# A change to a kernel

A Trainium2 kernel in raw Bass. Each change is traced through the code before it is run; then its result is given, and at the end why.

## The inputs

From the reference program:

~~~python
kernel_name = 'mk_decoder_postln_d1_seqx_r2_21c912'
~~~

The reference program's inputs, by name, type and shape:

~~~text
x: float32 [4, 2048, 512]
ctx_1024: float32 [4, 154, 512]
mask_Bx1x1xS2_ik0: int32 [4, 1, 1, 154]
L0_attn_W_qk: float32 [512, 512]
L0_attn_W_v: float32 [512, 512]
L0_attn_alibi_slope: float32 [1]
L0_xattn_Wv: float32 [512, 512]
L0_xattn_Wk: float32 [512, 512]
L0_xattn_Wq: float32 [512, 512]
L0_xattn_Wo: float32 [512, 512]
L0_ffn_Wv: float32 [512, 512]
L0_ffn_bv: float32 [512]
L0_ffn_Wg: float32 [8, 512]
L0_ffn_bg: float32 [8]
L0_ffn_Wp: float32 [8, 8, 512]
L0_ffn_alpha: float32 []
L0_ffn_g_r: float32 [8]
L0_ffn_b_r: float32 [8]
L0_ffn_g_c: float32 [8]
L0_ffn_b_c: float32 [8]
L0_ffn_W1: float32 [8, 32, 512]
L0_ffn_b1: float32 [8, 32]
L0_ffn_W2: float32 [8, 512, 32]
L0_ffn_b2: float32 [8, 512]
~~~

## The kernel

This version passes the check below. Parts that the changes do not touch are left out, as marked.

~~~python
from contextlib import ExitStack
import concourse.bass as bass
from concourse import mybir
P = 128
B, S, D = 4, 2048, 512
C = D // P
NT = S // P
CTX = 154
CREM = CTX - P
Q = 32
HEADS, DH = 16, 32
E, INNER, PV = 8, 32, 8
EPS = 1e-5
GW = E + E * PV + E * INNER
# ... lines 15 to 17 left out
FROM_ONE = 1
# ... lines 19 to 25 left out
def product(pe, out, left, right, start, stop, skip=False):
    (lh, ll), (rh, rl) = left, right
    pe.matmul(out, ll, rh, start=start, stop=False, skip_group_check=skip)
    pe.matmul(out, lh, rl, start=False, stop=False, skip_group_check=skip)
    return pe.matmul(out, lh, rh, start=False, stop=stop, skip_group_check=skip)
class Chain:
    def __init__(self, engine, sem, per_pass, before=0):
        self.engine, self.sem, self.per_pass, self.n, self.before = engine, sem, per_pass, 0, before
# ... lines 34 to 37 left out
class Weight:
    def __init__(self, nc, scope, name, dram):
        rows, n = dram.shape
        self.chunks, self.dram = rows // P, dram
        self.taken = self.chunks + (name == "w2")
        shape = [P, self.chunks, n]
        self.high = scope.enter_context(nc.sbuf_tensor(f"post_{name}_hi", shape, F32R))
        with ExitStack() as first:
            self.whole = first.enter_context(nc.sbuf_tensor(f"post_{name}", shape, F32))
        self.low = scope.enter_context(nc.sbuf_tensor(f"post_{name}_lo", shape, F32R))
        self.pair = self.high, self.low
# ... lines 49 to 53 left out
    def take_high(self, act, c):
        act.wait_ge(self.loaded, 16)
        act.activation(self.high[:, c, :], self.whole[:, c, :], ACT.Copy).then_inc(self.high_taken, 1)
    def take_low(self, dve, c):
        dve.wait_ge(self.high_taken, c + 1)
        dve.tensor_tensor(self.low[:, c, :], self.whole[:, c, :], self.high[:, c, :].bitcast(F32),
                          ALU.subtract).then_inc(self.low_taken, 1)
    def low_rows_into_high(self, dve, c, rows):
        dve.wait_ge(self.low_taken, self.chunks)
        dve.tensor_copy(self.high[rows, c, :], self.low[rows, c, :].bitcast(F32)).then_inc(self.low_taken, 1)
    def wait_split(self, pe):
        pe.wait_ge(self.low_taken, self.taken)
class TurnedRows:
    def __init__(self, nc, scope, dram):
        self.dram = dram
        self.tiles = [scope.enter_context(nc.sbuf_tensor(f"post_x1T_{part}", [P, 16, C, Q], F32R)) for part in ("hi", "lo")]
        self.landed = scope.enter_context(nc.semaphore("p_x1T_in"))
        self.rows_stored = [scope.enter_context(nc.semaphore(f"a_stored{i}")) for i in range(2)]
        self.stored = [scope.enter_context(nc.semaphore(f"a_x1T_stored{i}")) for i in range(2)]
    def load(self, sp, g):
        for part in range(2):
            tiles = self.dram[part][bass.ds(g, 1)].rearrange("g j t (a k) n -> j k (g t a) n", a=4)
            for j in range(4):
                sp.dma_start(self.tiles[part][Q * j:Q * j + Q].bitcast(F32).rearrange("k m c n -> k m (c n)"), tiles[j]) \
                  .then_inc(self.landed, 16)
def attention_part(nc, xT, ident, ready, turned, ctx, fold, x_rows, xT_tiles, wqk_d, wvT_d, slope_d, x1_d):
    NCH = [(i + 4) // 4 for i in range(NT)]
    CUM = [sum(NCH[:i]) for i in range(NT + 1)]
    ROWS = CUM[NT]
    def scored(i, k):
        last, single = NCH[i] - 1, i % 4 == 0 and i > 0
        start = 512 * k - (P if single and k == last else 0)
        end = min(512 * (k + 1) - (P if single and k == last - 1 else 0), (i + 1) * P)
        return start, end - start
    def step(name, *at, ahead=False):
        return (name, ahead, *at)
    def weighted(i, between):
        n = NCH[i]
        steps = [step("pT", i, 0)] + between[0]
        for k in range(n):
            steps += [step("pT", i, k + 1)] * (k + 1 < n) + [step("pv", i, k)]
            steps += [step("out", i)] * (k == n - 1)
            steps += between[1] if k == 0 else between[2] if k == n - 2 else []
        return steps + between[3]
    LEAD = 3
    PAIRS = (NT - 2) // 2
    def loop_steps(more):
        def turn(i):
            return [step("xt", i)] * (i >= 0)
        def high(i):
# ... lines 104 to 127 stand in the diff
        between[2] = [*high(NT - 2), *between[2], *low(NT - 2)]
# ... lines 129 to 137 stand in the diff
        before = sum(KINDS[other] * len(uses[ring][other]) for other in list(KINDS)[:list(KINDS).index(kind)])
        count = len(uses[ring][kind])
        n = before + uses[ring][kind].index(key)
        if KINDS[kind] == 1:
            return n // per
        assert count % 2 == 0
        return i * (count // per) + n // per
    def bank_of(ring, kind, key):
        return position(ring, kind, 0, key) % 2
    with ExitStack() as scope:
        def sb(name, shape, dt=F32):
            return scope.enter_context(nc.sbuf_tensor("attn_" + name, shape, dt))
        def sem(name):
            return scope.enter_context(nc.semaphore(name))
        def split(name, shape):
            return sb(name + "_hi", shape, F32R), sb(name + "_lo", shape, F32R)
        NB = B * CTX
        with ExitStack() as early:
            def early_sb(name, shape, dt=F32):
                return early.enter_context(nc.sbuf_tensor("ctx_" + name, shape, dt))
            ctx_sb = early_sb("ctx", [P, C, NB])
            ctx_wk = early_sb("wk", [P, C, D])
            ctx_wv = early_sb("wv", [P, C, D])
            ctx_kT = early_sb("kT_all", [P, B, C, CTX])
            ctx_vm = early_sb("vm_all", [P, B, D])
            ctx_vr = early_sb("vr_all", [P, B, C, P])
            mask_in = early_sb("mask_in", [1, B, CTX], I32)
            mask_row = early_sb("mask_row", [1, B, CTX])
            folded = early_sb("folded", [P, C, GW])
            fold_bv = early_sb("fold_bv", [P, C])
            fold_bg = early_sb("fold_bg", [1, GW])
        v = split("v", [P, NT, D])
        wqk = split("wqk", [P, C, D])
        wv = split("wv", [P, C, D])
# ... lines 172 to 182 stand in the diff
        row_sum = sb("row_sum", [P, 2])
        inv_sum = sb("inv_sum", [P, 1])
        stats = sb("stats", [P, 6])
        moments = sb("moments", [P, 2])
        spread = sb("spread", [P, 1])
        rstd = sb("rstd", [P, 1])
        minus_half = sb("minus_half", [P, 1])
        eps = sb("eps", [P, 1])
        unused = sb("unused", [P, 4])
        scores = [scope.enter_context(nc.psum_tensor(f"scores{i}", [P, 512], F32)) for i in range(4)]
        trp = [scope.enter_context(nc.psum_tensor(f"a_trp{i}", [P, 512], F32)) for i in range(2)]
        mmp = [scope.enter_context(nc.psum_tensor(f"a_mmp{i}", [P, 512], F32)) for i in range(2)]
        bank = scores + trp + mmp
# ... lines 196 to 213 left out
        x_in_full = [sem(f"a_x_in_full{i}") for i in range(2)]
        xT_hi = sem("a_xT_hi")
        xT_lo = sem("a_xT_lo")
        res_full = [sem(f"a_res_full{i}") for i in range(2)]
        stored, x1T_stored, x1T_d = turned.rows_stored, turned.stored, turned.dram
        tr_full = sem("a_tr_full")
        tr_hi = sem("a_tr_hi")
# ... lines 221 to 226 stand in the diff
        s_free = sem("a_s_free")
        max_ready = sem("a_max_ready")
        exp_done = sem("a_exp_done")
        pv_done = sem("a_pv_done")
        moments_ready = sem("a_moments_ready")
        spread_ready = sem("a_spread_ready")
        rstd_ready = sem("a_rstd_ready")
# ... lines 234 to 236 left out
        x1T_ready = sem("a_x1T_ready")
# ... lines 238 to 240 left out
        def iterations(engine, body):
            body("first", 0, 0)
            with engine.Fori(0, B - 1) as i:
                body("loop", i, i)
            body("last", B - 1, 0)
        def taken(engine, ring, kind, i, key):
            k = bank_of(ring, kind, key)
            engine.wait_ge((tr_free if ring == "tr" else mm_free)[k], position(ring, kind, i, key, 2) + FROM_ONE)
            return (trp if ring == "tr" else mmp)[k]
        def out_of_bank(engine, ring, kind, i, key):
            k = bank_of(ring, kind, key)
            engine.wait_ge((tr_free if ring == "tr" else mm_free)[k], position(ring, kind, i, key, 2) + (FROM_ONE + 1))
        stage = [probs[i][:].rearrange("p (c n) -> p c n", c=C) for i in range(2)]
        @block.sync
        def _(sp):
# ... lines 256 to 268 left out
            with sp.Fori(0, B) as b:
                for j in range(NT):
                    sp.wait_ge(xT_lo, b * NT + (FROM_ONE + max(j - 1, 0)))
                    sp.dma_start(x_in[j % 2][:], xT_tiles[bass.ds(b * NT + j, 1)].rearrange("a p n -> p (a n)")) \
                      .then_inc(x_in_full[j % 2], 16)
            sp.wait_ge(s_full, B * ROWS + FROM_ONE)
            sp.wait_ge(v_full, B * NT)
            ready[0].load(sp)
            for k in range(2):
                sp.wait_ge(x1T_stored[k], 32 * (4 // 2) + 16)
            turned.load(sp, 0)
# ... lines 280 to 282 left out
        def _(pool):
            pool.memset(ctx_vr[:], 0.0).then_inc(c_preset, 1)
            pool.memset(ident[:], 0.0).then_inc(constants, 1)
            pool.wait_ge(constants, 1)
            pool.affine_select(out=ident[:], in_=ident[:], compare_op=ALU.not_equal, fill=1.0, base=0,
# ... lines 288 to 292 left out
            pool.tensor_scalar(bias[:], bias[:], slope[:, 0:1], None, ALU.mult).then_inc(constants, 1)
# ... lines 294 to 302 left out
            pool.wait_ge(c_mask_made, 1)
            pool.dma_start(ctx["mask_d"].rearrange("(a b) n -> a b n", a=1), mask_row[:]).then_inc(c_stored, 16)
            pool.wait_ge(c_k_kept, 8)
            pool.dma_start(ctx["kT_d"].rearrange("b p n -> p b n"), ctx_kT[:].rearrange("p b c n -> p b (c n)")) \
                .then_inc(c_stored, 16)
            pool.wait_ge(c_v_kept, B)
# ... lines 309 to 314 stand in the diff
                for i in range(NT + 1):
                    if i < NT:
                        pool.wait_ge(stored[i % 2], 16 * (b * (NT // 2) + i // 2) + 16)
                        if i > 1:
                            pool.wait_ge(x1t_ready, b * NT + i - 1)
                        pool.sem_inc(passed, 1)
                        pool.dma_start(res[i % 2][:], x_rows[bass.ds(b * NT + i, 1)].rearrange("a p n -> p (a n)")) \
                            .then_inc(res_full[i % 2], 16)
                    if i > 0:
                        pool.wait_ge(moments_ready, b * NT + i)
# ... lines 325 to 340 stand in the diff
            pe.wait_ge(fold_loaded, 64)
            for h in range(C):
                for d in range(C):
                    mm = pe.matmul(bank[4 + h][:, 0:GW], stage[0][:, d, h * P:(h + 1) * P], stage[1][:, d, 0:GW],
                                   start=(d == 0), stop=(d == C - 1))
                mm.then_inc(fold_full, 1)
            for d in range(C):
                mm = pe.matmul(bank[3][0:1, 0:GW], fold_bv[:, d:d + 1], stage[1][:, d, 0:GW],
                               start=(d == 0), stop=(d == C - 1))
            mm.then_inc(fold_full, 1)
            pe.wait_ge(c_loaded, 32)
            for c in range(C):
                for pair in range(2):
                    if (c, pair) == (1, 1):
                        pe.wait_ge(fold_kept, C + 1)
                    for e in range(C):
                        mm = pe.matmul(bank[2 * c + pair][:, 0:2 * CTX], ctx_wk[:, e, c * P:(c + 1) * P],
                                       ctx_sb[:, e, pair * 2 * CTX:(pair + 1) * 2 * CTX],
                                       start=(e == 0), stop=(e == C - 1))
                    mm.then_inc(c_k_full, 1)
            pe.wait_ge(c_wv_loaded, 16)
            for b in range(B):
                for part, at, n in ((0, b * CTX, P), (1, b * CTX + P, CREM)):
                    pe.wait_ge(c_k_kept, b + 4 * part + 1)
                    for e in range(C):
                        mm = pe.matmul(bank[b + 4 * part][0:n, :], ctx_sb[:, e, at:at + n], ctx_wv[:, e, :],
                                       start=(e == 0), stop=(e == C - 1))
                mm.then_inc(c_v_full, 1)
            pe.wait_ge(weight_lo, 1)
            pe.wait_ge(constants, 2)
            for free in (s_full, pv_done):
                pe.sem_inc(free, FROM_ONE)
            def body(kind, batch, n):
                for key in PLANS[kind]:
                    what, ahead, i, *part = key
# ... lines 376 to 401 stand in the diff
                        pe.wait_ge(exp_done, b * NT + i + 1)
                        out = taken(pe, "tr", kind, n, key)
                        for t in range(min(4, i + 1 - 4 * k)):
                            at = (4 * k + t) * P
                            last = pe.transpose(out[:, t * P:(t + 1) * P], probs[i % 2][:, at:at + P], ident[:])
                        last.then_inc(tr_full, 1)
                    elif what == "pv":
                        if k == 0:
                            out_pv = taken(pe, "mm", kind, n, key)
                            if i > 0:
                                out_of_bank(pe, "mm", kind, n, ("v", False, i))
                        out_of_bank(pe, "tr", kind, n, ("pT", False, i, k))
                        for t in range(min(4, i + 1 - 4 * k)):
                            last = product(pe, out_pv[:], [h[:, t * P:(t + 1) * P] for h in pT[(CUM[i] + k) % 2]],
                                           [h[:, 4 * k + t, :] for h in v], 4 * k + t == 0, 4 * k + t == i)
                        last.then_inc(pv_done, 1)
                    elif what == "v":
                        if kind == "first":
                            pe.wait_ge(weight_lo, 2)
                        pe.wait_ge(xT_lo, b * NT + (FROM_ONE + i + 1))
                        out = taken(pe, "mm", kind, n, key)
                        for c in range(C):
                            last = product(pe, out[:], [t[:, c, i * P:(i + 1) * P] for t in xT],
# ... lines 425 to 431 stand in the diff
        def _(act):
            for h in range(C):
                act.wait_ge(fold_full, h + 1)
                act.activation(folded[:, h, :], bank[4 + h][:, 0:GW], ACT.Copy).then_inc(fold_kept, 1)
            for c in range(C):
                for pair in range(2):
                    act.wait_ge(c_k_full, 2 * c + pair + 1)
                    act.activation(ctx_kT[:, 2 * pair:2 * pair + 2, c, :],
                                   bank[2 * c + pair][:, 0:2 * CTX].rearrange("p (b n) -> p b n", b=2),
                                   ACT.Copy).then_inc(c_k_kept, 1)
            for w, pair in enumerate((wqk, wv)):
                act.wait_ge(weight_in, 16 * (w + 1))
                act.activation(pair[0][:], stage[w], ACT.Copy).then_inc(weight_hi, 1)
            def body(kind, batch, n):
                for key in PLANS[kind]:
                    what, ahead, i, *part = key
                    b = batch + 1 if ahead else batch
                    if what == "xT":
                        act.wait_ge(x_in_full[i % 2], 16 * (b * (NT // 2) + i // 2 + 1))
                        act.wait_ge(s_full, b * ROWS + FROM_ONE)
                        act.activation(xT[0][:, :, i * P:(i + 1) * P], x_in[i % 2][:].rearrange("p (c n) -> p c n", c=C),
                                       ACT.Copy).then_inc(xT_hi, 1)
                    elif what == "v":
                        if kind == "first":
                            act.wait_ge(c_stored, 96)
# ... lines 457 to 469 stand in the diff
                        act.wait_ge(pv_done, b * ROWS + (FROM_ONE + max(m - 1, 0)))
                        act.wait_ge(tr_full, position("tr", kind, n, key) + 1)
                        w = min(512, (i + 1) * P - k * 512)
                        act.activation(pT[m % 2][0][:, 0:w], trp[bank_of("tr", kind, key)][:, 0:w], ACT.Copy) \
# ... lines 474 to 479 stand in the diff
                        ready[0].take_high(act, i)
                    elif what == "exps":
                        act.wait_ge(max_ready, b * NT + i + 1)
                        act.activation(probs[i % 2][:, 0:(i + 1) * P], probs[i % 2][:, 0:(i + 1) * P], ACT.Exp,
                                       bias=neg_max[:, i % 2:i % 2 + 1],
                                       accum_out=row_sum[:, i % 2:i % 2 + 1]).then_inc(exp_done, 1)
            iterations(act, body)
        @block.vector
        def _(dve):
            dve.sem_inc(xT_lo, FROM_ONE)
# ... lines 490 to 492 left out
            for w, pair in enumerate((wqk, wv)):
                dve.wait_ge(weight_hi, w + 1)
                dve.tensor_tensor(pair[1][:], stage[w], pair[0][:].bitcast(F32), ALU.subtract).then_inc(weight_lo, 1)
            dve.wait_ge(weight_lo, 2)
            dve.wait_ge(c_mask_loaded, 16)
            dve.tensor_scalar(mask_row[:], mask_in[:], 0, NEG, ALU.is_equal, ALU.mult).then_inc(c_mask_made, 1)
            dve.wait_ge(c_preset, 1)
            for b in range(B):
# ... lines 501 to 503 left out
                for r in range(4):
                    last = dve.tensor_copy(ctx_vr[32 * r:32 * r + CREM, b, :, r * DH:(r + 1) * DH], src[:, :, r, :])
                last.then_inc(c_v_kept, 1)
            dve.wait_ge(c_k_kept, 8)
            dve.wait_ge(c_v_kept, B)
            for free in (*tr_free, *mm_free, s_free):
                dve.sem_inc(free, FROM_ONE)
            def body(kind, batch, n):
                chain = Chain(dve, chain_sem, NT * 2)
                if kind != "first":
                    dve.wait_ge(constants, 7)
                for key in PLANS[kind]:
                    what, ahead, i, *part = key
                    b = batch + 1 if ahead else batch
                    r = res[i % 2]
                    if what == "xT":
                        dve.wait_ge(xT_hi, b * NT + i + 1)
                        dve.tensor_tensor(xT[1][:, :, i * P:(i + 1) * P],
                                          x_in[i % 2][:].rearrange("p (c n) -> p c n", c=C),
                                          xT[0][:, :, i * P:(i + 1) * P].bitcast(F32), ALU.subtract).then_inc(xT_lo, 1)
                    elif what == "v":
                        k = bank_of("mm", kind, key)
# ... lines 526 to 536 stand in the diff
                        w = min(512, (i + 1) * P - part[0] * 512)
                        dve.wait_ge(tr_hi, position("tr", kind, n, key) + 1)
                        dve.tensor_tensor(pT_lo[:, 0:w], trp[k][:, 0:w], pT_hi[:, 0:w].bitcast(F32),
                                          ALU.subtract).then_inc(tr_free[k], 1)
                    elif what == "scores":
                        k = part[0]
                        start, w = scored(i, k)
                        at = S - (i + 1) * P + start
                        dve.wait_ge(s_full, b * ROWS + (FROM_ONE + CUM[i] + k + 1))
                        dve.sem_inc(passed, 1)
                        dve.tensor_tensor_reduce(probs[i % 2][:, start:start + w], scores[k][:, 0:w],
                                                 bias[:, at:at + w], 1.0, CUT, ALU.add, ALU.max,
                                                 chunk_max[:, k:k + 1]).then_inc(s_free, 1)
                        if k == NCH[i] - 1:
                            dve.wait_ge(s_free, b * ROWS + (FROM_ONE + CUM[i + 1]))
                            dve.tensor_reduce(neg_max[:, i % 2:i % 2 + 1], chunk_max[:, 0:NCH[i]], X, ALU.max,
                                              negate=True).then_inc(max_ready, 1)
                    elif what == "out":
                        k = bank_of("mm", kind, ("pv", False, i, 0))
                        chain.link(dve.reciprocal(inv_sum[:], row_sum[:, i % 2:i % 2 + 1]), b)
                        dve.wait_ge(res_full[i % 2], 16 * (b * (NT // 2) + i // 2 + 1))
                        dve.wait_ge(pv_done, b * ROWS + (FROM_ONE + CUM[i + 1]))
                        dve.scalar_tensor_tensor(r[:], mmp[k][:], inv_sum[:, 0:1], r[:],
                                                 ALU.mult, ALU.add).then_inc(mm_free[k], 1)
                        out_of_bank(dve, "mm", kind, n, ("pv", False, i, 0))
# ... lines 562 to 566 left out
                    elif what == "x1":
                        dve.wait_ge(rstd_ready, b * NT + i + 1)
                        dve.tensor_scalar(r[:], r[:], moments[:, 0:1], rstd[:, 0:1],
                                          ALU.subtract, ALU.mult).then_inc(x1_ready, 1)
                    elif what == "xt":
                        dve.wait_ge(x1_ready, b * NT + i + 1)
                        dve.wait_ge(x1T_stored[i % 2], 32 * (b * (NT // 2) + i // 2) + 16)
                        blocks = x1T_out[i % 2][1][:].bitcast(F32)
                        dve.transpose(blocks.rearrange("p j c n -> p c j n"),
                                      r[:].rearrange("p (c j n) -> p c j n", c=C, j=4)).then_inc(x1t_ready, 1)
                    elif what == "xl":
                        dve.wait_ge(x1T_hi_ready, b * NT + i + 1)
                        high, low = x1T_out[i % 2]
                        dve.tensor_tensor(low[:], low[:].bitcast(F32), high[:].bitcast(F32),
                                          ALU.subtract).then_inc(x1T_ready, 1)
                assert chain.n in (0, chain.per_pass)
            iterations(dve, body)
def post_part(nc, ident, ready, turned, wg_d, w2_d, x1_d, kT_d, vm_d, vr_d, mask_d, bg_d, alpha_d, gain_d, shift_d, out_d):
# ... lines 585 to 588 left out
    TR = T * P
    KINDS = {"Q": 1, "QAW": 1, "QAM": 1, "QAMF": G - 3, "AMF": 1, "MF": 1, "F": 1}
    SCHEDULE = """
        pT.0.0 pT.0.1 xq.3 norm.1 qe.3 ranks pT.0.2 scores.2 values wo.0 gate_exp exps.2.0 wa.0 wo.1 exps.2.1 wa.1 res.0 split.0
        pT.1.0 pT.1.1 wo.2 norm.2 res.1 weigh pT.1.2 x2.0 scores.3 wa.2 wo.3 x2.1 exps.3.0 inv.0 pv.0 wa.3 exps.3.1 om.0 oT.0
        pT.2.0 pT.2.1 yv.0 norm.3 res.2 res.3 rows pT.2.2 x2.2 hT.0 scores.4 x2T.0 yw.0 ye.0 x2.3 exps.4.0 exps.4.1 split.1
        pT.3.0 pT.3.1 gate.0 norm.4 ga.0 ys.0 yv.1 pT.3.2 hT.1 scores.5 x2T.1 yw.1 ye.1 y.0 inv.1 pv.1 exps.5.0 exps.5.1 om.1 oT.1
        pT.4.0 pT.4.1 yv.2 norm.5 ys.1 hT.2 pT.4.2 scores.6 x2T.2 yw.2 ye.2 y.1 gate.1 exps.6.0 ga.1 exps.6.1
        pT.5.0 pT.5.1 yv.3 norm.6 ys.2 hT.3 pT.5.2 scores.7 x2T.3 yw.3 ye.3 y.2 inv.2 pv.2 exps.7.0 exps.7.1 om.2 oT.2 split.2
# ... lines 598 to 600 left out
    LAST = {
# ... lines 602 to 612 left out
    APART = ("MF", "F")
    FILL = """
# ... lines 615 to 629 left out
    def plan(kind):
        steps = [step for step in LAST.get(kind, FILL if kind in ("QAW", "QAM") else SCHEDULE).split()
# ... lines 632 to 636 left out
    PLANS = {kind: plan(kind) for kind in KINDS}
    uses = {ring: {kind: [s for s in plan if s[0] in names and not (s[0] == "yv" and kind in APART)]
# ... lines 639 to 643 left out
    def position(ring, kind, i, key, per=1):
        n, count = before_kind(ring, kind) + uses[ring][kind].index(key), len(uses[ring][kind])
        if KINDS[kind] == 1:
            return n // per
        assert count % per == 0
        return i * (count // per) + n // per
    def bank_of(ring, kind, key):
        return (before_kind(ring, kind) + uses[ring][kind].index(key)) % 2
# ... lines 652 to 655 left out
    with ExitStack() as scope:
        def sb(name, shape, dt=F32):
            return scope.enter_context(nc.sbuf_tensor("post_" + name, shape, dt))
        def sem(name):
            return scope.enter_context(nc.semaphore("p_" + name))
        def split(name, shape):
            return sb(name + "_hi", shape, F32R), sb(name + "_lo", shape, F32R)
# ... lines 663 to 665 left out
        x1T, x1T_in = turned.tiles, turned.landed
# ... lines 667 to 673 left out
        qT = sb("qT", [P, C, TR])
        probs = [sb(f"probs{i}", [P, HALF, CTX]) for i in range(2)]
        probs_end = [sb(f"probs_end{i}", [P, HALF, 32]) for i in range(2)]
        pT = sb("pT", [P, 5, TR])
# ... lines 678 to 692 left out
        before = sb("before", [P, E, E])
# ... lines 694 to 729 left out
        scores = scope.enter_context(nc.psum_tensor("p_scores", [P, 4, 512], F32))
        trp = [scope.enter_context(nc.psum_tensor(f"p_trp{i}", [P, 512], F32)) for i in range(2)]
        mmp = [scope.enter_context(nc.psum_tensor(f"p_mmp{i}", [P, 512], F32)) for i in range(2)]
# ... lines 733 to 740 left out
        tr_full = sem("tr_full")
        tr_hi = sem("tr_hi")
        tr_free = [sem(f"tr_free{i}") for i in range(2)]
        mm_full = sem("mm_full")
        mm_free = [sem(f"mm_free{i}") for i in range(2)]
# ... lines 746 to 784 left out
        def high_taken(engine, kind, i, *key):
            engine.wait_ge(tr_hi, position("hi", kind, i, key) + 1)
        def product_out(engine, kind, i, *key):
            k, n = bank_use("mm", kind, i, *key)
            engine.wait_ge(mm_free[k], n + 1)
# ... lines 790 to 799 left out
        def _(sp):
# ... lines 801 to 808 left out
            def load_keys(g):
                b = g // (NT // T)
                sp.dma_start(mask_row[:], mask_d[bass.ds(b, 1)].broadcast_to([P, CTX])).then_inc(keys_in, 16)
                sp.dma_start(kT[:].rearrange("p c n -> p (c n)"),
                             kT_d[bass.ds(b, 1)].rearrange("a p n -> p (a n)")).then_inc(keys_in, 16)
            def load_values(g):
                b = g // (NT // T)
                sp.dma_start(vm[:], vm_d[bass.ds(b, 1)].rearrange("a p n -> p (a n)")).then_inc(values_in, 16)
# ... lines 817 to 838 left out
            for k in range(2):
                sp.wait_ge(turned.rows_stored[k], 16 * B * NT // 2 + 16)
                sp.wait_ge(turned.stored[k], 32 * B * NT // 2 + 16)
# ... lines 842 to 848 left out
        def _(pool):
# ... lines 850 to 865 left out
            for c in range(C):
                square_part = ready[2].whole[:, c, c * P:(c + 1) * P]
                pool.tensor_tensor(square_part, square_part, ident[:], ALU.add).then_inc(identity_added, 1)
            def body(kind, q, a, m, f, i):
                for what, *at in PLANS[kind]:
                    t = at[0] if at else 0
                    if what == "norm":
# ... lines 873 to 875 left out
                        pool.tensor_tensor(probs_end[k][:, :, 0:CREM], probs[k][:, :, P:CTX],
                                           ones[:].unsqueeze(2).broadcast_to([P, HALF, CREM]),
                                           ALU.mult).then_inc(probs_ready, 1)
# ... lines 879 to 901 left out
                    elif what == "weigh":
# ... lines 903 to 905 left out
                        pool.tensor_tensor(h, h, half_w[:].unsqueeze(3).broadcast_to([P, T, E, INNER]),
                                           ALU.mult).then_inc(hid_ready, 1)
# ... lines 908 to 932 left out
        def _(pe):
            def body(kind, q, a, m, f, i):
                def tr_bank(*key):
                    k, n = bank_use("tr", kind, i, *key)
                    pe.wait_ge(tr_free[k], n)
                    return trp[k]
                def mm_bank(*key):
                    k, n = bank_use("mm", kind, i, *key)
                    pe.wait_ge(mm_free[k], n)
                    return mmp[k]
                def tr_out(*key):
                    k, n = bank_use("tr", kind, i, *key)
                    pe.wait_ge(tr_free[k], n + 1)
                def turn(src, chunks, *key):
                    out = tr_bank(*key)
                    for c in range(chunks):
                        last = pe.transpose(out[:, c * P:(c + 1) * P], src[:, c * P:(c + 1) * P], ident[:])
                    last.then_inc(tr_full, 1)
# ... lines 951 to 954 left out
                for what, *numbers in PLANS[kind]:
                    at, *part = numbers or (0,)
                    if what == "xq":
# ... lines 958 to 960 left out
                        for c in range(C):
                            last = product(pe, out[:], [h[:, c, at * P:(at + 1) * P] for h in wq],
                                           [h[:, :, c, :] for h in x1T], c == 0, c == C - 1)
                        last.then_inc(mm_full, 1)
                    elif what == "scores":
# ... lines 966 to 972 left out
                        for t2 in range(2):
                            t = 2 * pair + t2
                            for r in range(4):
                                rows = slice(32 * r, 32 * r + 32)
                                last = pe.matmul(scores[:, r, t2 * CTX:(t2 + 1) * CTX],
                                                 qT[rows, c, t * P:(t + 1) * P], kT[rows, c, :],
                                                 start=True, stop=True, skip_group_check=True)
                        last.then_inc(s_full, 1)
                    elif what == "pT":
# ... lines 982 to 987 left out
                        if k < 2:
                            for r in range(4):
                                last = pe.transpose(out[:, r * P:(r + 1) * P], probs[at % 2][:, 4 * k + r, 0:P], ident[:])
                        else:
                            ends = probs_end[at % 2][:].rearrange("p j n -> p (j n)")
                            for t2 in range(2):
                                last = pe.transpose(out[:, t2 * P:(t2 + 1) * P], ends[:, t2 * P:(t2 + 1) * P], ident[:])
                        last.then_inc(tr_full, 1)
                    elif what == "inv":
                        pe.wait_ge(inv_spread, a * NH + 2 * at + 2)
                        out = tr_bank(what, at)
                        for t in range(T):
                            heads = inv_wide[:, (2 * at + t // 2) % 4, t % 2].rearrange("p r n -> p (r n)")
                            last = pe.transpose(out[:, t * P:(t + 1) * P], heads, ident[:])
                        last.then_inc(tr_full, 1)
                    elif what == "pv":
                        if at == 0:
                            pe.wait_ge(values_in, 32 * (a + 1))
                        turned = dict(bank_use("tr", kind, i, "pT", 2 * at + 1, k) for k in range(3))
                        for k, n in turned.items():
                            pe.wait_ge(tr_free[k], n + 1)
# ... lines 1009 to 1015 left out
                    elif what == "wo":
# ... lines 1017 to 1019 left out
                        for c in range(C):
                            last = product(pe, out[:], [h[:, c, at * P:(at + 1) * P] for h in oT], [h[:, c, :] for h in wo],
                                           c == 0, c == C - 1)
                        last.then_inc(mm_full, 1)
                    elif what == "x2T":
                        pe.wait_ge(x2_ready, m * T + (FROM_ONE + at + 1))
                        turn(x2[:, at, :], C, what, at)
                    elif what == "gate":
                        tr_out("x2T", at)
                        out = mm_bank(what, at)
                        for c in range(C):
                            last = product(pe, out[:, 0:GW], [h[:, c, :] for h in x2T[at]], [h[:, c, :] for h in wg],
                                           c == 0, c == C - 1)
                        last.then_inc(mm_full, 1)
# ... lines 1034 to 1046 left out
                    elif what == "yw":
# ... lines 1048 to 1051 left out
                        last = pe.matmul(out, hT[at % 2][0][:, 2, :], w2[0][:, 2, :], start=False, stop=True)
                        if kind in APART:
                            last.then_inc(y_full, 1)
                        else:
                            last.then_inc(mm_full, 1)
            iterations(pe, body)
        @block.scalar
        def _(act):
            def body(kind, q, a, m, f, i):
                def high(out, chunks, *key):
                    k, n = use("tr", kind, i, *key)
                    act.wait_ge(tr_full, n + 1)
                    act.activation(out, trp[k][:, 0:chunks * P].rearrange("p (c n) -> p c n", c=chunks),
                                   ACT.Copy).then_inc(tr_hi, 1)
# ... lines 1066 to 1069 left out
                if kind == "QAM":
                    act.wait_ge(small_in, 64)
                    act.activation(alpha[:], alpha[:], ACT.Tanh, scale=0.5).then_inc(alpha_tanh, 1)
                for what, *numbers in PLANS[kind]:
                    at, *part = numbers or (0,)
                    if what == "pT":
                        k, u = use("tr", kind, i, what, at, *part)
                        act.wait_ge(tr_full, u + 1)
                        pair = at % 2
                        if part[0] < 2:
                            t = 2 * pair + part[0]
                            act.activation(pT[:, 0:4, t * P:(t + 1) * P],
                                           trp[k][:].rearrange("p (r n) -> p r n", r=4), ACT.Copy).then_inc(tr_free[k], 1)
                        else:
                            act.activation(pT[:, 4, 2 * pair * P:(2 * pair + 2) * P], trp[k][:, 0:2 * P], ACT.Copy) \
                               .then_inc(tr_free[k], 1)
# ... lines 1086 to 1089 left out
                    elif what == "exps":
                        g = q if at < 2 else a
                        act.wait_ge(s_out, g * NH + at + 1)
                        for j in range(4 * part[0], 4 * part[0] + 4):
                            head = probs[at % 2][:, j, :]
                            act.activation(head, head, ACT.Exp, bias=shift[:, at % 2, j:j + 1],
                                           scale=float(DH) ** -0.5,
# ... lines 1097 to 1100 left out
                    elif what == "x2":
                        act.wait_ge(offset_a_ready, m * T + at + 1)
                        act.activation(x2[:, at, :], x2[:, at, :], ACT.Identity, bias=offset_a[:, at:at + 1],
                                       scale=rstd_a[:, at:at + 1]).then_inc(x2_ready, 1)
# ... lines 1105 to 1138 left out
        def _(dve):
            def body(kind, q, a, m, f, i):
# ... lines 1141 to 1150 left out
                def low(out, hi, chunks, what, at):
                    k, _ = use("tr", kind, i, what, at)
                    high_taken(dve, kind, i, what, at)
                    dve.tensor_tensor(out, trp[k][:, 0:chunks * P].rearrange("p (c n) -> p c n", c=chunks),
                                      hi.bitcast(F32), ALU.subtract).then_inc(tr_free[k], 1)
# ... lines 1156 to 1303 left out
def build(nc, a):
    def scratch(name, shape, dt=F32):
        return nc.dram_tensor(name, shape, dt, kind="Internal").ap()
# ... lines 1307 to 1315 left out
    with ExitStack() as scope:
        ident = scope.enter_context(nc.sbuf_tensor("ident", [P, P], F32))
        with ExitStack() as first:
            xT = [first.enter_context(nc.sbuf_tensor(f"attn_xT_{part}", [P, C, S], F32R)) for part in ("hi", "lo")]
        ready = [Weight(nc, scope, name, a[key]) for name, key in
                 (("wq", "xattn_wqT"), ("wo", "xattn_woT"), ("wv", "ffn_wvT"))]
        turned = TurnedRows(nc, scope, [scratch(f"x1T_{part}", [B * NT // 4, 4, 4, P, P]) for part in ("hi", "lo")])
# ... lines 1323 to 1367 left out
~~~

## The check

Each version is built for the chip and then run in the instruction-level simulator with its race detector on. The run must end, and the outputs must be finite and agree with the reference within bounds. A version can fail by a data race, a semaphore race, a deadlock, NaN or inf, wrong values, a read of memory that it has not written, or a refusal by the build. The simulator fills memory that was never written with NaN and refuses most reads of bytes that still belong to an earlier tile.

## Change 1, to the kernel above

~~~diff
--- before.py
+++ after.py
@@ -104,24 +104,31 @@
             return [step("xh", i)] * (i >= 0)
         def low(i):
             return [step("xl", i)] * (i >= 0)
+        def value(*at):
+            return [step("v", i) for i in at]
+        def query(h, i):
+            return [step("q", (i + 1) // 2, h)]
         steps = []
         for i in range(NT):
             steps += [step("scores", i, k) for k in range(NCH[i])]
             steps += [step("x1", i - 2)] * (i > 1)
             splits = [step("xT", j) for j in (2 * i + LEAD, 2 * i + LEAD + 1) if j < NT]
-            vs = [[step("v", 2 * i + 1)], [step("v", 2 * i + 2)]] if i < PAIRS else [[], []]
             if i == 0:
-                steps += [step("exps", 0), *splits, step("q", 1), *vs[0], step("qT", 1), *vs[1]]
-            elif i < NT - 1:
-                turned = [*vs[0], step("qT", i + 1)]
-                steps += weighted(i - 1, ([step("exps", i), *splits, step("q", i + 1), *turn(i - 2)],
-                                          [*turned, *high(i - 2)], [], [*vs[1], *low(i - 2)]))
+                steps += [step("exps", 0), *splits, *value(1, 2)]
+            elif i == NT - 1:
+                ahead = [[step("xT", j, ahead=True)] if more else [] for j in range(LEAD)]
+                steps += weighted(i - 1, ([step("exps", i), *value(i), *ahead[0], *turn(i - 2)],
+                                          [*ahead[1], *high(i - 2)], [*ahead[2], *low(i - 2)], []))
+            elif i % 2:
+                steps += weighted(i - 1, ([step("exps", i), *splits, *query(0, i), *turn(i - 2)],
+                                          [*query(1, i), *high(i - 2)], [],
+                                          [*value(*[3 * (i // 2) + 3] * (i < 6)), *low(i - 2)]))
             else:
-                ahead = [[step("xT", j, ahead=True)] if more else [] for j in range(LEAD)]
-                steps += weighted(i - 1, ([step("exps", i), step("v", i), *ahead[0], *turn(i - 2)],
-                                          [*ahead[1], *high(i - 2)], [*ahead[2], *low(i - 2)], []))
+                first, second = (3 * (i // 2) + 1, [3 * (i // 2) + 2]) if i < 6 else (i // 2 + 7, [])
+                steps += weighted(i - 1, ([step("exps", i), *splits, *value(first), *turn(i - 2)],
+                                          [*value(*second), *high(i - 2)], [], low(i - 2)))
         if more:
-            between = [[step(name, 0, ahead=True)] for name in ("q", "qT", "v")] + [[]]
+            between = [[step("q", 0, h, ahead=True) for h in range(2)], [], [step("v", 0, ahead=True)], []]
         else:
             between = [[], [step("w", 0)], [step("w", 1)], [step("w", 2), step("w", 3)]]
         between[1] = [step("x1", NT - 2), *turn(NT - 2), *between[1]]
@@ -129,9 +136,9 @@
         between[3] = [step("x1", NT - 1), *turn(NT - 1), *between[3], *high(NT - 1), *low(NT - 1)]
         return steps + weighted(NT - 1, between)
     KINDS = {"first": 1, "loop": B - 1, "last": 1}
-    PLANS = {"first": [step("xT", j) for j in range(LEAD)] + [step("q", 0), step("v", 0), step("qT", 0)],
+    PLANS = {"first": [step("xT", j) for j in range(LEAD)] + [step("q", 0, 0), step("q", 0, 1), step("v", 0)],
              "loop": loop_steps(True), "last": loop_steps(False)}
-    uses = {"tr": {kind: [s for s in plan if s[0] in ("qT", "pT")] for kind, plan in PLANS.items()},
+    uses = {"tr": {kind: [s for s in plan if s[0] == "pT"] for kind, plan in PLANS.items()},
             "mm": {kind: [s for s in plan if s[0] in ("q", "v") or (s[0] == "pv" and s[-1] == 0)]
                    for kind, plan in PLANS.items()}}
     def position(ring, kind, i, key, per=1):
@@ -172,11 +179,11 @@
         bias = sb("alibi", [P, S])
         probs = [sb(f"probs{i}", [P, S]) for i in range(2)]
         pT = [split(f"pT{i}", [P, 512]) for i in range(2)]
-        qT = split("qT", [P, C, P])
-        q_row = sb("q_row", [P, D])
+        qT = split("qT", [P, C, 2 * P])
         x_in = [sb(f"x_in{i}", [P, D]) for i in range(2)]
         res = [sb(f"res{i}", [P, D]) for i in range(2)]
-        x1T_out = [split(f"x1T{i}", [P, 4, C, Q]) for i in range(2)]
+        x1T_high = sb("x1T_hi", [P, 4, C, Q], F32R)
+        x1T_out = [(x1T_high, sb(f"x1T{i}_lo", [P, 4, C, Q], F32R)) for i in range(2)]
         slope = sb("slope", [P, 1])
         chunk_max = sb("chunk_max", [P, 4])
         neg_max = sb("neg_max", [P, 2])
@@ -221,6 +228,7 @@
         tr_free = [sem(f"a_tr_free{i}") for i in range(2)]
         v_full = sem("a_v_full")
         q_full = sem("a_q_full")
+        q_hi = sem("a_q_hi")
         v_hi = sem("a_v_hi")
         mm_free = [sem(f"a_mm_free{i}") for i in range(2)]
         s_full = sem("a_s_full")
@@ -309,6 +317,12 @@
             pool.dma_start(ctx["vm_d"].rearrange("b p n -> p b n"), ctx_vm[:]).then_inc(c_stored, 16)
             pool.dma_start(ctx["vr_d"].rearrange("b p n -> p b n"), ctx_vr[:].rearrange("p b c n -> p b (c n)")) \
                 .then_inc(c_stored, 16)
+            def store_turned(b, j):
+                pool.wait_ge(x1T_ready, b * NT + j + 1)
+                for part in range(2):
+                    pool.dma_start(x1T_d[part][bass.ds(b * (NT // 4) + j // 4, 1), :, j % 4].rearrange("g j p n -> p (g j) n"),
+                                   x1T_out[j % 2][part][:].bitcast(F32).rearrange("p j c n -> p j (c n)")) \
+                        .then_inc(x1T_stored[j % 2], 16)
             for k, free in enumerate((*stored, *x1T_stored)):
                 pool.dma_start(unused[:, k:k + 1], slope_d.broadcast_to([P, 1])).then_inc(free, 16)
             with pool.Fori(0, B) as b:
@@ -325,16 +339,14 @@
                         pool.tensor_tensor(spread[:], moments[:, 1:2], eps[:], ALU.add).then_inc(spread_ready, 1)
                         pool.wait_ge(spread_ready, b * NT + i)
                         pool.tensor_tensor(rstd[:], spread[:], minus_half[:], ALU.pow).then_inc(rstd_ready, 1)
+                    if i > 1:
+                        store_turned(b, i - 2)
+                    if i > 0:
                         pool.wait_ge(x1_ready, b * NT + i)
                         pool.sem_inc(passed, 1)
                         pool.dma_start(x1_d[bass.ds(b * NT + i - 1, 1)].rearrange("a p n -> p (a n)"),
                                        res[(i - 1) % 2][:]).then_inc(stored[(i - 1) % 2], 16)
-                    for j in [i - 2] * (i > 1) + [i - 1] * (i == NT):
-                        pool.wait_ge(x1T_ready, b * NT + j + 1)
-                        for part in range(2):
-                            pool.dma_start(x1T_d[part][bass.ds(b * (NT // 4) + j // 4, 1), :, j % 4].rearrange("g j p n -> p (g j) n"),
-                                           x1T_out[j % 2][part][:].bitcast(F32).rearrange("p j c n -> p j (c n)")) \
-                                .then_inc(x1T_stored[j % 2], 16)
+                store_turned(b, NT - 1)
             pool.wait_ge(c_stored, 96)
         @block.tensor
         def _(pe):
@@ -376,26 +388,24 @@
                     b = batch + 1 if ahead else batch
                     k = part[0] if part else 0
                     if what == "q":
-                        pe.wait_ge(xT_lo, b * NT + (FROM_ONE + i + 1))
+                        pe.wait_ge(xT_lo, b * NT + (FROM_ONE + 2 * i + 2))
                         out = taken(pe, "mm", kind, n, key)
-                        for c in range(C):
-                            last = product(pe, out[:], [t[:, c, i * P:(i + 1) * P] for t in xT],
-                                           [t[:, c, :] for t in wqk], c == 0, c == C - 1)
+                        for half in range(2):
+                            e = 2 * k + half
+                            for c in range(C):
+                                last = product(pe, out[:, half * 2 * P:(half + 1) * 2 * P],
+                                               [t[:, c, e * P:(e + 1) * P] for t in wqk],
+                                               [t[:, c, 2 * i * P:(2 * i + 2) * P] for t in xT], c == 0, c == C - 1)
                         last.then_inc(q_full, 1)
-                    elif what == "qT":
-                        out_of_bank(pe, "mm", kind, n, ("q", ahead, i))
-                        out = taken(pe, "tr", kind, n, key)
-                        for c in range(C):
-                            last = pe.transpose(out[:, c * P:(c + 1) * P], q_row[:, c * P:(c + 1) * P], ident[:])
-                        last.then_inc(tr_full, 1)
                     elif what == "scores":
-                        if k == 0 and i > 0:
-                            out_of_bank(pe, "tr", kind, n, ("qT", False, i))
+                        if k == 0 and i > 0 and i % 2 == 0:
+                            for h in range(2):
+                                out_of_bank(pe, "mm", kind, n, ("q", False, i // 2, h))
                         earlier = CUM[i - 1] + k + 1 if i > 0 and k < NCH[i - 1] else 0
                         pe.wait_ge(s_free, b * ROWS + (FROM_ONE + earlier))
                         start, w = scored(i, k)
                         for c in range(C):
-                            last = product(pe, scores[k][:, 0:w], [t[:, c, :] for t in qT],
+                            last = product(pe, scores[k][:, 0:w], [t[:, c, i % 2 * P:(i % 2 + 1) * P] for t in qT],
                                            [t[:, c, start:start + w] for t in xT], c == 0, c == C - 1)
                         last.then_inc(s_full, 1)
                     elif what == "pT":
@@ -425,7 +435,8 @@
                                            [t[:, c, :] for t in wv], c == 0, c == C - 1)
                         last.then_inc(v_full, 1)
                 if kind != "last":
-                    out_of_bank(pe, "tr", kind, n, ("qT", kind == "loop", 0))
+                    for h in range(2):
+                        out_of_bank(pe, "mm", kind, n, ("q", kind == "loop", 0, h))
                     out_of_bank(pe, "mm", kind, n, ("v", kind == "loop", 0))
             iterations(pe, body)
         @block.scalar
@@ -457,13 +468,11 @@
                         act.wait_ge(v_full, b * NT + i + 1)
                         act.activation(v[0][:, i, :], mmp[bank_of("mm", kind, key)][:], ACT.Copy).then_inc(v_hi, 1)
                     elif what == "q":
-                        act.wait_ge(q_full, b * NT + i + 1)
-                        k = bank_of("mm", kind, key)
-                        act.activation(q_row[:], mmp[k][:], ACT.Copy, scale=float(D) ** -0.5).then_inc(mm_free[k], 1)
-                    elif what == "qT":
-                        act.wait_ge(tr_full, position("tr", kind, n, key) + 1)
-                        act.activation(qT[0][:], trp[bank_of("tr", kind, key)][:].rearrange("p (c n) -> p c n", c=C),
-                                       ACT.Copy).then_inc(tr_hi, 1)
+                        h = part[0]
+                        act.wait_ge(q_full, b * NT + 2 * i + h + 1)
+                        act.activation(qT[0][:, 2 * h:2 * h + 2, :],
+                                       mmp[bank_of("mm", kind, key)][:].rearrange("p (c n) -> p c n", c=2),
+                                       ACT.Copy, scale=float(D) ** -0.5).then_inc(q_hi, 1)
                     elif what == "pT":
                         k = part[0]
                         m = CUM[i] + k
@@ -474,6 +483,7 @@
                            .then_inc(tr_hi, 1)
                     elif what == "xh":
                         act.wait_ge(x1t_ready, b * NT + i + 1)
+                        act.wait_ge(x1T_stored[(i + 1) % 2], 32 * (b * (NT // 2) + (i + 1) // 2) + 16)
                         high, low = x1T_out[i % 2]
                         act.activation(high[:], low[:].bitcast(F32), ACT.Copy).then_inc(x1T_hi_ready, 1)
                     elif what == "w":
@@ -526,11 +536,13 @@
                         dve.wait_ge(v_hi, b * NT + i + 1)
                         dve.tensor_tensor(v[1][:, i, :], mmp[k][:], v[0][:, i, :].bitcast(F32), ALU.subtract) \
                            .then_inc(mm_free[k], 1)
-                    elif what == "qT":
-                        k = bank_of("tr", kind, key)
-                        dve.wait_ge(tr_hi, position("tr", kind, n, key) + 1)
-                        dve.tensor_tensor(qT[1][:], trp[k][:].rearrange("p (c n) -> p c n", c=C),
-                                          qT[0][:].bitcast(F32), ALU.subtract).then_inc(tr_free[k], 1)
+                    elif what == "q":
+                        k, h = bank_of("mm", kind, key), part[0]
+                        dve.wait_ge(q_hi, b * NT + 2 * i + h + 1)
+                        dve.scalar_tensor_tensor(qT[1][:, 2 * h:2 * h + 2, :],
+                                                 mmp[k][:].rearrange("p (c n) -> p c n", c=2), float(D) ** -0.5,
+                                                 qT[0][:, 2 * h:2 * h + 2, :].bitcast(F32),
+                                                 ALU.mult, ALU.subtract).then_inc(mm_free[k], 1)
                     elif what == "pT":
                         k = bank_of("tr", kind, key)
                         pT_hi, pT_lo = pT[(CUM[i] + part[0]) % 2]
~~~

### Trace

1. The hunks in order.
- `loop_steps`: `value` and `query` are added, `qT` steps are dropped, `v` and `q` are re-placed, and `between` changes for `more`.
- `PLANS["first"]` holds `q.0.0 q.0.1 v.0`. The `tr` ring holds only `pT`.
- SBUF: `qT` becomes [P,C,256] twice, `q_row` goes, and one `x1T_high` serves both `x1T_out` pairs.
- A semaphore `q_hi` is added.
- Pool: `store_turned(b, i-2)` now stands before the `x1_ready` wait, and tile 15 is stored after the loop.
- PE: `q` makes transposed queries for two tiles, the `qT` branch goes, and scores pick a half by `i % 2`. The body-end waits change.
- ACT: `q` writes `qT[0]` and increments `q_hi`. `xh` gains a wait on `x1T_stored`.
- DVE: `q` writes `qT[1]` and frees the mm bank.

2. Values are listed by turn. i=0 gives 1,2; i=1 gives 3; i=2 gives 4,5; i=3 gives 6; i=4 gives 7,8; i=5 gives 9; i=6,8,10,12,14 give 10,11,12,13,14; i=15 gives 15; tile 0 comes ahead. Each occurs once and in order, so `v_full >= b*NT+i+1` keeps its meaning. `pv(i)` runs in turn i+1 and v(i) is always earlier. Splits 2i+3 and 2i+4 precede every v that needs them (turn 2: tiles 7,8 before v 4,5).

3. Queries: odd i gives pair (i+1)//2, so 1 to 7 at i=1..13, and pair 0 ahead. Pair 1 reads tiles 2,3 and waits `xT_lo >= b*NT+1+4`. Tile 3 is split in turn 0, so the wait is met. Pair 7 needs tile 15, split in turn 6. There are 16 steps per batch, so `b*NT + 2*i + h + 1` on `q_full` and `q_hi` counts exactly.

4. Ring counts. In mm, "first" has 3 uses. "loop" has 14+2 q, 15+1 v and 16 pv, which is 48 and even. "last" starts at 3+144. In tr, "first" has 0 and "loop" has 40, even. The assertion holds, and bank and count stay the parity and half of one global index.

5. Can an mm bank be needed while the open pv holds it? `out` comes only at k=n-1. Odd turn: q0 (bank A), pv (B), q1 (A), then, up to turn 5, v (B), which follows `out`. Even turn: v (A), pv (B) and, in turns 2 and 4, v (A). End of batch: v15 A, pv14 B, `out` 14, q0' A, q1' B, pv15 A, v0' B, then v1 on A after `out` 15. At most one other use falls between a pv and its `out`, on the other bank. No cycle arises.

6. Is `qT` overwritten under the scores? Pair p is made in turn 2p-1, after PE issued scores 2p-1, the last reader of pair p-1. The Trainium skill (TensorE: Matmul & The Clock Gate) states that matmuls start and complete in program order, so `q_full` implies those reads are done. ACT writes after `q_full`, and DVE after `q_hi`. Pair 0 ahead follows scores 15 in the same way.

7. Do scores see the finished pair? At even i>0 PE runs `out_of_bank` for `("q", False, i // 2, h)`, both h, and DVE increments `mm_free` at its `qT[1]` write, which itself follows ACT's write. An odd i uses the same pair, already waited for. Scores 0 is covered by the body-end waits, with key `("q", False, 0, h)` after "first" and `("q", True, 0, h)` after "loop", both present in the plans. DVE's read of the old `qT[0]` is also behind these waits before the next `q_full`.

8. Values. The left operand is wqk chunk c, columns of block e (M=128), and the right is 256 tokens, so the output is block e transposed, at columns half*256. ACT writes blocks 2h and 2h+1 from "(c n)" with c=2, which matches e = 2k+half. DVE forms mmp*scale - high with one PSUM input and one SBUF input, which is legal. Scores slice `i % 2 * P`, which parses as (i%2)*128 and selects tile i in its pair.

9. Two start groups share one bank. Half 1's start clears the bits of the whole bank. The Trainium skill (PSUM — Partial Sum Buffer) says only bits are cleared, not data, and half 0 has already had its last matmul with `stop` when half 1 begins. Nothing accumulates on half 0 afterwards. The sums are right. ACT and DVE read the bank one after the other through `q_hi`, and PE re-enters only after `mm_free`.

10. Is `xT` still safe? The ahead splits overwrite tiles 0 to 2 after `s_full` covers all scores. ACT has passed `q_full` of pair 7 and v 0..14 by then. v15 reads tile 15 only, rewritten in the next batch's turn 6, after ACT waited for its `v_full`. v0' is written after pv(15,2), while tile 0 of `v` is read only by pv(15,0).

11. Shared `x1T_high`. `xh(i)` waits `x1T_stored[(i+1)%2] >= 32*(8b+(i+1)//2)+16`. For i=0: index 1, 256b+16, the odd stores of earlier batches. For i=1: index 0, one store, tile 0. For i=8: index 1, four stores (1,3,5,7). For i=15: index 0, eight stores, through tile 14. Each store is two DMAs of 16, and `store_turned` waits `x1T_ready`, so DVE's read in `xl(i-1)` is done too. The next store on that semaphore is tile i+1, which needs a later `xh`, so no other DMA can fill the count.

12. Does the new ACT wait close a cycle with Pool? `xh(i-2)` in turn i needs the store of tile i-3, in Pool iteration i-1. Ahead of that store Pool needs xt(i-3), moments of tile i-2 and `x1T_ready` of tile i-3. All come from turn i-1. The preceding iteration needs x1 of i-3, also turn i-1. Pool gives rstd of tile i-2 before the store, so x1(i-2) is not held.

13. Tail: xh(14) needs store 13, in Pool iteration 15, after moments 14 and xl(13), both in turn 15. xh(15) needs store 14, in iteration 16, after moments 15 from `out` 15 and xl(14) in `between[2]`. `out` 15 precedes `between[3]`. The store now precedes the `x1_ready` wait. Tile 15 is stored inside the Fori. All 16 tiles are stored once.

14. Space: `qT` +4096 bytes, `q_row` -2048, `x1T` -2048, net zero. The early context block adds to 63,984 bytes, below the 65,536 of `v`, which takes its space, so the new `qT` does not reach it. ACT writes `v` first behind `c_stored >= 96`.

15. tr ring: `tr_full` and `tr_hi` are now fed only by pT, matching `position` from 0, and so is `tr_free` beyond the starting `FROM_ONE`. Removing `q_row` removes both its writer and its reader. Uses in omitted lines cannot be checked.

16. No fault is found. The riskiest access is ACT's write of the single `x1T_high`, closed by `act.wait_ge(x1T_stored[(i + 1) % 2], ...)` together with Pool's earlier store. Next is `qT`, closed by the paired `out_of_bank` waits. The forecast is a pass.

Verdict before the run: it passes the check (chance of passing: 86 in 100).

### Result

The version passed the check. It also gave the right result on a Trainium2 chip.

## Why change 1 passed

A near version deadlocked:

~~~text
DeadlockException: Deadlock detected!
simulate(): machine quiescent with 46 timeline(s) still parked — deadlock:
  core 0 I-12883: parked on SemWait { wait: SyncWait { sync_type: semaphore, id: 135, ant_name: Some("a_xT_lo"), wait_mode: sem_ge_reg, wait_value: None, wait_reg: Some("SP_tmp_110") }, receive_overhead_ns: 0 }
  core 0 I-2933: parked on SemWait { wait: SyncWait { sync_type: semaphore, id: 146, ant_name: Some("a_mm_free0"), wait_mode: sem_ge_reg, wait_value: None, wait_reg: Some("PE_tmp_2930") }, receive_overhead_ns: 29 }
~~~

From that version to this one (the hunks that bear on the fault; 2 others are left out):

~~~diff
--- before.py
+++ after.py
@@ -129,5 +129,5 @@
                                           [*value(*second), *high(i - 2)], [], low(i - 2)))
         if more:
-            between = [[step("q", 0, 0, ahead=True)], [step("q", 0, 1, ahead=True)], [step("v", 0, ahead=True)], []]
+            between = [[step("q", 0, h, ahead=True) for h in range(2)], [], [step("v", 0, ahead=True)], []]
         else:
             between = [[], [step("w", 0)], [step("w", 1)], [step("w", 2), step("w", 3)]]
~~~

The most fragile place is the end of a looping batch, where `pv` 15 holds one mm bank until DVE's `out` 15 releases it. `out` comes only after the last `pv` step. By the code, the two mm banks alternate with each use in `PLANS` order, so at most one other use may stand between that `pv` and its `out`.

The line that keeps this is `between = [[step("q", 0, h, ahead=True) for h in range(2)], [], [step("v", 0, ahead=True)], []]`. Both queries come before `pv` 15, and only `v` 0 falls inside.

The near version placed `q.0.1` in `between[1]` and `v` 0 in `between[2]`, both inside. `v` 0 was then two uses after `pv` 15, on the same bank. It is the last of the loop's 48 uses, with 3 before them: index 3 + 47 = 50, bank 0. The message shows PE parked on `a_mm_free0`. The needed release is `out` 15, which waits for a `pv` step that PE issues only after `v` 0. SP's wait on `a_xT_lo` is likely a consequence.

The Pool reordering is likely not the cause. In the old order, `x1` of the tile still comes before the `xh` that waits for the store. That order alone was not run.

The trace in hindsight. The forecast was right. Step 5 decided it: it traced `q0' A, q1' B, pv15 A, v0' B` and the limit of one other use between a `pv` and its `out`, which is what the near version broke.

Step 10 is false in "tile 0 of `v` is read only by pv(15,0)": `pv` with k = 0 reads it for all 16 tiles. pv(15,0) is the last such reader, so the order still holds.

The recounts agree: 48 mm uses, 40 tr uses, 63,984 bytes against 65,536, and the store counts in step 11. Step 14's placement of the early block under `v` rests on the allocator, and step 15 leaves omitted lines open. The pass supports both. Step 16 ranked `x1T_high` first, although the near failure concerned the mm banks.

To carry over. When steps move in a plan whose two PSUM banks alternate by use order, count the uses between the opening of each long-held bank and its release. A second use inside that span, if it stands before the held bank's last matmul, makes PE wait for a release that its own later matmuls must bring about.
